# A change to a kernel

A Trainium2 kernel in Tile. Each change is traced through the code before it is run; then its result is given, and at the end why.

## The inputs

The reference program's inputs, by name, type and shape:

~~~text
x: float32 [8, 256, 256]
ctx_1024: float32 [8, 77, 256]
fside_BxS2_0: float32 [8, 77]
mask_BxS2_bk0: bool [8, 77]
g_xattn: float32 [4]
g_ffn: float32 [4]
L0_xattn_Wq: float32 [256, 256]
L0_xattn_bq: float32 [256]
L0_xattn_Wk: float32 [256, 256]
L0_xattn_bk: float32 [256]
L0_xattn_Wv: float32 [256, 256]
L0_xattn_bv: float32 [256]
L0_ffn_gate_w: float32 [8, 256]
L0_ffn_gate_bias: float32 [8]
L0_ffn_w1: float32 [8, 256, 256]
L0_ffn_w3: float32 [8, 256, 256]
L0_ffn_w2: float32 [8, 256, 256]
L0_ffn_sw1: float32 [512, 256]
L0_ffn_sw3: float32 [512, 256]
L0_ffn_sw2: float32 [256, 512]
L1_xattn_Wq: float32 [256, 256]
L1_xattn_Wk: float32 [256, 256]
L1_xattn_Wv: float32 [256, 256]
L1_xattn_Wo: float32 [256, 256]
L1_ffn_centroids: float32 [8, 256]
L1_ffn_ln_g: float32 [8, 256]
L1_ffn_ln_b: float32 [8, 256]
L1_ffn_w1: float32 [8, 256, 1024]
L1_ffn_b1: float32 [8, 1024]
L1_ffn_w2: float32 [8, 1024, 256]
L1_ffn_b2: float32 [8, 256]
L2_xattn_ln_x_g: float32 [256]
L2_xattn_ln_x_b: float32 [256]
L2_xattn_ln_l_g: float32 [256]
L2_xattn_ln_l_b: float32 [256]
L2_xattn_q_gamma: float32 [64]
L2_xattn_k_gamma: float32 [64]
L2_xattn_W_q: float32 [256, 256]
L2_xattn_W_kv: float32 [256, 512]
L2_xattn_W_out: float32 [256, 256]
L2_xattn_b_out: float32 [256]
L2_ffn_Ws1: float32 [256, 128]
L2_ffn_Ws2: float32 [128, 256]
L2_ffn_W1: float32 [8, 256, 128]
L2_ffn_W2: float32 [8, 128, 256]
L2_ffn_Wr: float32 [256, 8]
L3_xattn_Wq: float32 [256, 256]
L3_xattn_bq: float32 [256]
L3_xattn_Wkv: float32 [256, 512]
L3_xattn_bkv: float32 [512]
L3_xattn_Wp: float32 [256, 256]
L3_xattn_bp: float32 [256]
L3_ffn_Wg: float32 [256, 8]
L3_ffn_bg: float32 [8]
L3_ffn_We: float32 [8, 256, 256]
L3_ffn_be: float32 [8, 256]
~~~

## The kernel

This version passes the check below. Parts that the changes do not touch are left out, as marked.

~~~python
from contextlib import ExitStack
import concourse.bass as bass
import concourse.tile as tile
from concourse import mybir
from concourse.bass_types import dram_disjoint_views
from concourse.masks import make_identity
from concourse._compat import with_exitstack
F32 = mybir.dt.float32
AF = mybir.ActivationFunctionType
ALU = mybir.AluOpType
AX = mybir.AxisListType
P = 128
B, S, S2, D = 8, 256, 77, 256
NT = B * S // P
NB = 4
TB = NT // NB
E = 8
EPS = 1e-5
NEG = -3.0e38
CAP = 384
SLOTS = E * CAP
FAR = 16384.0
TILES0 = (2 * B * S - E) // P + E + 1
COLS = {}
# ... lines 25 to 32 left out
NCOLS = _n
ROWS = {}
# ... lines 35 to 41 left out
NROWS = _n
def skewed(works):
    live = []
    works = iter(works)
    more = True
    while more or live:
        new = next(works, None) if more else None
        if new is None:
            more = False
        else:
            live[:0] = new if isinstance(new, list) else [new]
        for w in list(live):
            if next(w, "end") == "end":
                live.remove(w)
def rounds_later(n, work):
    for _ in range(n):
        yield
    yield from work
@with_exitstack
def tile_gated_blocks(ctx: ExitStack, tc: tile.TileContext, a, out):
    nc = tc.nc
    const = ctx.enter_context(tc.tile_pool(name="const", bufs=1))
    wpool = ctx.enter_context(tc.tile_pool(name="w", bufs=2))
    act = ctx.enter_context(tc.tile_pool(name="act", bufs=2))
    small = ctx.enter_context(tc.tile_pool(name="small", bufs=4))
    ps2 = ctx.enter_context(tc.tile_pool(name="ps2", bufs=2, space=bass.MemoryType.PSUM))
    ps1 = ctx.enter_context(tc.tile_pool(name="ps1", bufs=4, space=bass.MemoryType.PSUM))
    def two_banks(name):
        return ps2.tile([P, 2, 512], F32, tag="two", name=name)
    def one_bank(name):
        return ps1.tile([P, 512], F32, tag="one", name=name)
    x = [const.tile([P, D], F32, tag=f"x{t}", name=f"x{t}") for t in range(NT)]
    x_in = a["x"].rearrange("b (s p) d -> (b s) p d", p=P)
    x_out = out.rearrange("b (s p) d -> (b s) p d", p=P)
    rows = const.tile([P, NROWS], F32, tag="rows", name="rows")
    nc.sync.dma_start(out=rows, in_=a["rows"].partition_broadcast(P))
    for t in range(TB):
        nc.sync.dma_start(out=x[t], in_=x_in[t])
    cols = const.tile([P, NCOLS], F32, tag="cols", name="cols")
    nc.sync.dma_start(out=cols, in_=a["cols"])
    ctxT = const.tile([P, 2, B * S2], F32, tag="ctxT", name="ctxT")
    nc.sync.dma_start(out=ctxT, in_=a["ctxT"])
    wexp = wpool.tile([P, 8192], F32, tag="wexp", bufs=1, name="wexp")
    def load_attn_weights(layer):
        w = wpool.tile([P, 2, 1024], F32, tag="wattn", bufs=1, name=f"wattn{layer}")
        src = a[f"wattn{layer}"]
        nc.sync.dma_start(out=w[:, :, : src.shape[2]], in_=src)
        return w
    wattn0 = load_attn_weights(0)
    for t in range(TB, NT):
        nc.sync.dma_start(out=x[t], in_=x_in[t])
    gatew = const.tile([P, 4, 2, E], F32, tag="gatew", name="gatew")
    nc.sync.dma_start(out=gatew, in_=a["gatew"])
    ebias = const.tile([E, D], F32, tag="ebias", name="ebias")
    nc.sync.dma_start(out=ebias, in_=a["ebias"])
    ident = const.tile([P, P], F32, tag="ident", name="ident")
    make_identity(nc, ident)
    eps = const.tile([P, 1], F32, tag="eps", name="eps")
    nc.gpsimd.memset(eps, EPS)
    eps2 = const.tile([P, 1], F32, tag="eps2", name="eps2")
    nc.gpsimd.memset(eps2, EPS * EPS)
    desc = const.tile([P, 1, E], F32, tag="desc", name="desc")
    for e in range(E):
        nc.gpsimd.memset(desc[:, :, e : e + 1], float(E - e))
    head8 = const.tile([P, 8], F32, tag="head8", name="head8")
# ... lines 107 to 115 left out
    head4 = const.tile([P, 4], F32, tag="head4", name="head4")
# ... lines 117 to 119 left out
    ones_f = act.tile([P, P], F32, tag="sq", name="ones_f")
    nc.gpsimd.memset(ones_f, 1.0)
    ones = const.tile([P, P], BF16, tag="ones", name="ones")
# ... lines 123 to 127 left out
    before = const.tile([P, P], BF16, tag="before", name="before")
    nc.gpsimd.tensor_copy(before, ones_f)
    first_place = const.tile([P, 1, E], F32, tag="first_place", name="first_place")
    for e in range(E):
        nc.gpsimd.memset(first_place[:, :, e : e + 1], float(e * CAP))
    numbers = const.tile([P, TILES0, 1], F32, tag="numbers", name="numbers")
    for i in range(TILES0):
        nc.gpsimd.memset(numbers[:, i : i + 1, :], float(i))
    up_to = const.tile([P, E, E], F32, tag="up_to", name="up_to")
# ... lines 137 to 139 left out
    dram = ctx.enter_context(tc.tile_pool(name="dram", bufs=1, space=bass.MemoryType.DRAM))
    sorted_in = dram.tile([SLOTS, D], F32, tag="sorted_in", name="sorted_in")
    sorted_out = dram.tile([SLOTS + 1, D], F32, tag="sorted_out", name="sorted_out")
    scattered = dram_disjoint_views(sorted_in[:, :], NT)
    plain_in = dram.tile([NT * P, D], F32, tag="plain_in", name="plain_in")
    zeros = act.tile([P, 1, D], F32, tag="sq", name="zeros")
    nc.gpsimd.memset(zeros, 0.0)
    sorted0_in = dram.tile([TILES0 * P, D], F32, tag="sorted0_in", name="sorted0_in")
    sorted0_out = dram.tile([TILES0 * P, D], F32, tag="sorted0_out", name="sorted0_out")
    scattered0 = dram_disjoint_views(sorted0_in[:, :], 2 * NT)
    w0up = wexp
    for e in range(0, E, 2):
        nc.sync.dma_start(
            out=w0up[:, e * 1024 : (e + 2) * 1024], in_=a["w0up"][:, e * 1024 : (e + 2) * 1024]
        )
    w0down = act.tile([P, E * 512], F32, tag="h", name="w0down")
    shared0 = [act.tile([P, 1024], F32, tag="vl", name=f"shared0_{i}") for i in range(2)]
    shared0 += [act.tile([P, 512], F32, tag="oT", name=f"shared0_{i}") for i in (2, 3)]
    off = 0
    for w in shared0:
        nc.sync.dma_start(out=w, in_=a["w0s"][:, off : off + w.shape[1]])
        off += w.shape[1]
    nc.sync.dma_start(out=w0down, in_=a["w0down"])
    for rows_, n in ((sorted0_in, TILES0), (sorted_in, SLOTS // P)):
        nc.sync.dma_start(
            out=rows_.rearrange("(n p) d -> p n d", p=P), in_=zeros.to_broadcast([P, n, D])
        )
    nc.sync.dma_start(out=sorted_out[SLOTS : SLOTS + 1, :], in_=zeros[:1, 0, :])
    def col(name, i=0, n=P):
        return cols[:n, COLS[name] + i : COLS[name] + i + 1]
    def row(name, n=P):
        lo, hi = ROWS[name]
        return rows[:n, lo:hi]
    th = const.tile([P, 8], F32, tag="th", name="th")
    nc.scalar.activation(th, row("g"), AF.Tanh)
    def add_scaled(t, y, scale):
        nc.vector.scalar_tensor_tensor(x[t], y, scale, x[t], ALU.mult, ALU.add)
    def moments(src, n, np_=P, name=""):
        mv = small.tile([P, 8, 2], F32, tag="mv", name=f"mv{name}")
        for j in range(n):
            st = small.tile([P, 6], F32, tag="st", name=f"st{name}_{j}")
            nc.vector.bn_stats(st[:np_], src(j))
            nc.vector.bn_aggr(mv[:np_, j, :], st[:np_])
        return mv
    def scales(mv, n, np_=P, times=1, name=""):
        sd = small.tile([P, 8], F32, tag="sd", name=f"sd{name}")
        add, scale = (eps, 1.0) if times == 1 else (eps2, 1.0 + EPS)
        nc.scalar.activation(
            sd[:np_, :n], mv[:np_, :n, 1], AF.Sqrt, bias=add[:np_], scale=scale
        )
        rs = small.tile([P, 8], F32, tag="rs", name=f"rs{name}")
        nc.vector.reciprocal(rs[:np_, :n], sd[:np_, :n])
        return rs
    def normalize(src, dst, n, np_=P, times=1, name=""):
        mv = moments(src, n, np_, name)
        rs = scales(mv, n, np_, times, name)
        for j in range(n):
            nc.vector.tensor_scalar(
                dst(j), src(j), mv[:np_, j, 0:1], rs[:np_, j : j + 1], ALU.subtract, ALU.mult
            )
        return mv, rs
    def norm_block(blk, name, times=1):
        xn = act.tile([P, TB, D], F32, tag="xn", name=f"xn_{name}_{blk}")
        normalize(
            lambda j: x[blk * TB + j], lambda j: xn[:, j, :], TB, P, times, f"{name}_{blk}"
        )
        return xn
    def transposed(src, name):
        pt = two_banks(f"pt_{name}")
        for c in range(2):
            for j in range(TB):
                nc.tensor.transpose(
                    pt[:, c, j * P : (j + 1) * P], src[:, j, c * P : (c + 1) * P], ident
                )
        return pt
    def to_features(xn, name):
        pt = transposed(xn, name)
        xT = act.tile([P, 2, 512], F32, tag="xT", bufs=4, name=f"xT_{name}")
        nc.scalar.copy(xT[:, 0, :], pt[:, 0, :])
        nc.vector.tensor_copy(xT[:, 1, :], pt[:, 1, :])
        return xT
    def context_keys(w, bias, name):
        kT = act.tile([P, 2, B * S2], F32, tag="kT", bufs=1, name=f"kT_{name}")
        half = B * S2 // 2
        for c in range(2):
            pk = two_banks(f"pk_{name}_{c}")
            for n in range(2):
                for dc in range(2):
                    nc.tensor.matmul(
                        pk[:, n, :half],
                        w[:, dc, 256 + c * P : 256 + (c + 1) * P],
                        ctxT[:, dc, n * half : (n + 1) * half],
# ... lines 232 to 235 left out
            if bias is None:
                nc.vector.tensor_copy(dst, pk[:, :, :half])
            else:
                nc.vector.tensor_scalar(dst, pk[:, :, :half], col(bias, c), None, ALU.add)
        return kT
    def context_values(w, bias, heads, name):
        hd = D // heads
        v = act.tile([S2, B, heads, hd + 1], F32, tag="v", bufs=1, name=f"v_{name}")
# ... lines 244 to 262 left out
    def queries(w, xT, finish, name):
        qT = act.tile([P, 2, 512], F32, tag="features", bufs=3, name=f"qT_{name}")
        pq = two_banks(f"pq_{name}")
        for c in range(2):
            for dc in range(2):
                nc.tensor.matmul(
                    pq[:, c, :], w[:, dc, c * P : (c + 1) * P], xT[:, dc, :],
                    start=(dc == 0), stop=(dc == 1),
                )
            finish(qT[:, c, :], pq[:, c, :], c)
        return qT
    def project_out(b, av, w, gate, name):
        oT = act.tile([P, 2, S], F32, tag="oT", name=f"oT_{name}_{b}")
# ... lines 276 to 286 left out
    def attention0():
# ... lines 288 to 291 left out
        def work(b, qT):
            q0 = (b % 2) * 2
            ps = one_bank(f"s_L0_{b}")
            psv = ps[:, : 2 * S2].rearrange("p (j k) -> p j k", k=S2)
            for j in range(2):
                for c in range(2):
                    nc.tensor.matmul(
                        psv[:, j, :],
                        qT[:, c, (q0 + j) * P : (q0 + j + 1) * P],
                        kT[:, c, b * S2 : (b + 1) * S2],
                        start=(c == 0),
                        stop=(c == 1),
                    )
            m = small.tile([P, 16, 1], F32, tag="m", name=f"m_L0_{b}")
            nc.vector.tensor_reduce(m[:, :2, :], psv, AX.X, ALU.max)
            sp = act.tile([P, 16, S2], F32, tag="sp", bufs=3, name=f"sp_L0_{b}")
            nc.vector.tensor_tensor(
                sp[:, :2, :], psv, m[:, :2, :].to_broadcast([P, 2, S2]), ALU.subtract
            )
            yield
            pt = one_bank(f"spt_L0_{b}")
            for j in range(2):
                nc.tensor.transpose(pt[:S2, j * P : (j + 1) * P], sp[:, j, :], ident)
            pT = act.tile([S2, 2 * P], F32, tag="kd", name=f"pT_L0_{b}")
            nc.scalar.activation(pT, pt[:S2, : 2 * P], AF.Exp)
            yield
            for j in range(2):
                t = 2 * b + j
                av = one_bank(f"av_L0_{t}")
                nc.tensor.matmul(
                    av[:, : D + 1], pT[:, j * P : (j + 1) * P], v[:, b, 0, :], start=True, stop=True
                )
                rec = small.tile([P, 1], F32, tag="rec0", name=f"rec_L0_{t}")
                nc.vector.reciprocal(rec, av[:, D : D + 1])
                nc.vector.tensor_scalar(rec, rec, gate, None, ALU.mult)
                add_scaled(t, av[:, :D], rec)
        def works():
            for blk in range(NB):
                xT = to_features(norm_block(blk, "A0"), f"A0_{blk}")
                qT = queries(
                    w, xT,
                    lambda o, i, c: nc.vector.tensor_scalar(o, i, col("L0_bq", c), None, ALU.add),
                    f"L0_{blk}",
                )
                for b in (2 * blk, 2 * blk + 1):
                    yield work(b, qT)
        skewed(works())
    def attention16(layer, w, gate, kbias, vbias, q_finish, key_bias, out_bias, after=None,
                    arrive=None, meanwhile=iter(())):
        L = f"L{layer}"
        qTs = {}
        def block(blk):
            if arrive is not None:
                arrive(blk)
            xn = norm_block(blk, f"A{layer}")
            yield
            if out_bias is not None:
                for t in range(blk * TB, (blk + 1) * TB):
                    nc.gpsimd.tensor_tensor(x[t], x[t], out_bias, ALU.add)
            xT = to_features(xn, f"A{layer}_{blk}")
            yield
            qTs[blk] = queries(w, xT, q_finish, f"{L}_{blk}")
        first = block(0)
        for step in (meanwhile, first, meanwhile, first):
            next(step, None)
        kT = context_keys(w, kbias, L)
        v = act.tile([S2, B, 8, 48], F32, tag="v", bufs=1, name=f"v_{L}")
        nc.gpsimd.memset(v[:, :, :, 16:32], 0.0)
        for b in range(B):
            pv = one_bank(f"pv_{L}_{b}")
            for dc in range(2):
                nc.tensor.matmul(
                    pv[:S2, :D], ctxT[:, dc, b * S2 : (b + 1) * S2], w[:, dc, 512:768],
# ... lines 365 to 377 left out
        def block_keys(b):
            kd = act.tile([P, 2, 4, S2], F32, tag="kd", name=f"kd_{L}_{b}")
            for c in range(2):
                nc.gpsimd.tensor_tensor(
                    kd[:, c],
                    kT[:, c : c + 1, b * S2 : (b + 1) * S2].to_broadcast([P, 4, S2]),
                    head4.unsqueeze(2).to_broadcast([P, 4, S2]),
                    ALU.mult,
                )
            return kd
        def scores(t, qT, kd):
            b, j = t // 2, t % TB
            sp = act.tile([P, 16, S2], F32, tag="sp", bufs=3, name=f"sp_{L}_{t}")
            m = small.tile([P, 16, 1], F32, tag="m", name=f"m_{L}_{t}")
            for c in range(2):
# ... lines 393 to 401 left out
                psv = ps[:, :, : 4 * S2].rearrange("p a (h k) -> p a h k", k=S2)
                spc = sp[:, 8 * c : 8 * c + 8, :]
                spv = spc.rearrange("p (a h) k -> p a h k", a=2)
                mc = m[:, 8 * c : 8 * c + 8, :]
# ... lines 406 to 414 left out
                else:
# ... lines 416 to 421 left out
                    nc.gpsimd.tensor_tensor(spc, spc, mc.to_broadcast([P, 8, S2]), ALU.subtract)
            return sp
        def weights(sp, t):
            z = small.tile([P, 16, 1], F32, tag="m", name=f"z_{L}_{t}")
            for c in range(2):
                spc = sp[:, 8 * c : 8 * c + 8, :]
                zc = z[:, 8 * c : 8 * c + 8, :]
                nc.scalar.activation(spc, spc, AF.Exp)
                nc.vector.tensor_reduce(zc, spc, AX.X, ALU.add)
                nc.vector.reciprocal(zc, zc)
                nc.gpsimd.tensor_tensor(spc, spc, zc.to_broadcast([P, 8, S2]), ALU.mult)
        def turned(sp, pT, t):
            j = t % 2
            for g in range(4):
                pt = one_bank(f"spt_{L}_{t}_{g}")
                for i in range(4):
                    nc.tensor.transpose(pt[:S2, i * P : (i + 1) * P], sp[:, 4 * g + i, :], ident)
                nc.scalar.copy(
                    pT[:, 4 * g : 4 * g + 4, j * P : (j + 1) * P],
                    pt[:S2, :].rearrange("p (h q) -> p h q", q=P),
                )
        pTs = {}
        def work(t, qT, kd):
            b = t // 2
            sp = scores(t, qT, kd)
            yield
            weights(sp, t)
            yield
            if t % 2 == 0:
                pTs[b] = act.tile([S2, 16, S], F32, tag="h", name=f"pT_{L}_{b}")
            turned(sp, pTs[b], t)
            yield
            if t % 2 == 0:
                return
            av = one_bank(f"av_{L}_{b}")
            for c in range(2):
                for i in range(2):
                    for g in range(4):
                        pair = 4 * c + g
                        nc.tensor.matmul(
                            av[32 * g : 32 * g + 32, c * S : (c + 1) * S],
                            v[:, b, pair, 16 * i : 16 * i + 32],
                            pTs[b][:, 2 * pair + i, :],
                            start=(i == 0),
                            stop=(i == 1),
                            tile_position=(0, 32 * g),
                        )
            yield from project_out(b, av, w, gate, L)
        def works():
            next(first, None)
            for blk in range(NB):
                for t in range(blk * TB, (blk + 1) * TB):
                    if t % 2 == 0:
                        kd = block_keys(t // 2)
                    new = [work(t, qTs[blk], kd)]
                    if t % TB == 1 and blk + 1 < NB:
                        new.append(block(blk + 1))
                    if t % TB == 3 and after is not None and blk > 0:
                        new = [rounds_later(1, after(blk - 1))] + new
                    yield new
            if after is not None:
                for _ in range(4):
                    yield iter(())
                yield after(NB - 1)
        skewed(works())
    def rms_scales(ss, np_, n, name):
        nc.scalar.activation(ss[:np_, :n], ss[:np_, :n], AF.Sqrt, scale=1.0 / 64.0)
        nc.vector.tensor_scalar(ss[:np_, :n], ss[:np_, :n], 1e-8, None, ALU.max)
        nc.vector.reciprocal(ss[:np_, :n], ss[:np_, :n])
    def context2():
        w = load_attn_weights(2)
        half = B * S2 // 2
        kept = const.tile([P, B, S2], mybir.dt.uint8, tag="kept", name="kept")
        nc.sync.dma_start(
            out=kept.rearrange("p b k -> p (b k)"), in_=a["mask"].partition_broadcast(P)
        )
        away = const.tile([P, B, S2], F32, tag="away", name="away")
        nc.vector.tensor_scalar(away, kept, 1.0, -NEG, ALU.subtract, ALU.mult)
        bout = const.tile([P, D], F32, tag="bout", name="bout2")
        nc.vector.tensor_scalar(bout, row("L2_bout"), th[:, 2:3], None, ALU.mult)
        cx = act.tile([S2, B, D], F32, tag="h", name="cx")
        nc.sync.dma_start(out=cx, in_=a["ctx"])
        normalize(lambda b: cx[:, b, :], lambda b: cx[:, b, :], B, S2, 1, "cx")
        cxT = act.tile([P, 2, B * S2], F32, tag="kT", bufs=1, name="cxT")
        for c in range(2):
            pt = two_banks(f"pt_cx_{c}")
            for b in range(B):
                nc.tensor.transpose(
                    pt[:, b // 4, (b % 4) * S2 : (b % 4 + 1) * S2],
                    cx[:, b, c * P : (c + 1) * P],
                    ident[:S2, :S2],
                )
            nc.vector.tensor_scalar(
                cxT[:, c, :].rearrange("p (n k) -> p n k", k=half), pt[:, :, :half],
                col("L2_xg", c), col("L2_xb", c), ALU.mult, ALU.add,
            )
        vc = act.tile([S2, B, D], F32, tag="v", bufs=1, name="vc")
        ssc = small.tile([P, 32], F32, tag="ss", name="ssc")
        for b in range(B):
            pk = one_bank(f"pk_cx_{b}")
            for dc in range(2):
                nc.tensor.matmul(
                    pk[:S2, :], cxT[:, dc, b * S2 : (b + 1) * S2], w[:, dc, 256:768],
                    start=(dc == 0), stop=(dc == 1),
                )
            nc.vector.tensor_copy(cx[:, b, :], pk[:S2, :D])
            nc.scalar.copy(vc[:, b, :], pk[:S2, D:])
            sq = act.tile([P, 512], F32, tag="sq", name=f"sq_cx_{b}")
            nc.scalar.activation(sq[:S2, :D], pk[:S2, :D], AF.Square)
            nc.vector.tensor_reduce(
                ssc[:S2, 4 * b : 4 * b + 4], sq[:S2, :D].rearrange("p (h d) -> p h d", d=64),
                AX.X, ALU.add,
            )
        rms_scales(ssc, S2, 32, "cx")
        cxv = cx.rearrange("p b (h d) -> p (b h) d", d=64)
        nc.vector.tensor_tensor(
            cxv, cxv, ssc[:S2, :].unsqueeze(2).to_broadcast([S2, 32, 64]), ALU.mult
        )
        kcT = act.tile([P, 2, B * S2], F32, tag="kT", bufs=1, name="kcT")
        for c in range(2):
            pt = two_banks(f"pt_kc_{c}")
            for b in range(B):
                nc.tensor.transpose(
                    pt[:, b // 4, (b % 4) * S2 : (b % 4 + 1) * S2],
                    cx[:, b, c * P : (c + 1) * P],
                    ident[:S2, :S2],
                )
            nc.vector.tensor_scalar(
                kcT[:, c, :].rearrange("p (n k) -> p n k", k=half), pt[:, :, :half],
                col("L2_kg"), None, ALU.mult,
            )
        return w, kcT, vc, away, bout
    def attention2(w, kcT, vc, away, bout):
        gate = th[:, 2:3]
        chunks = ((0, S2), (S2, P), (S2 + P, P))
        n_keys = S2 + S
        def scores(t, qT, kT):
            b, j = t // 2, t % TB
            sp = act.tile([P, 4, n_keys], F32, tag="sp", bufs=3, name=f"sp_L2_{t}")
            m = small.tile([P, 16, 1], F32, tag="m", name=f"m_L2_{t}")
            z = small.tile([P, 16, 1], F32, tag="m", name=f"z_L2_{t}")
            for c in range(2):
                ps = two_banks(f"s_L2_{t}_{c}")
                for h in range(2):
                    nc.tensor.matmul(
                        ps[:, h, :n_keys],
                        qT[h * 64 : (h + 1) * 64, c, j * P : (j + 1) * P],
                        kT[h * 64 : (h + 1) * 64, c, b % 2, :],
                        start=True, stop=True,
                    )
                nc.vector.tensor_tensor(
                    ps[:, :, :S2], ps[:, :, :S2], away[:, b : b + 1, :].to_broadcast([P, 2, S2]),
                    ALU.add,
                )
                mc = m[:, 2 * c : 2 * c + 2, :]
                nc.vector.tensor_reduce(mc, ps[:, :, :n_keys], AX.X, ALU.max, negate=True)
                for h in range(2):
                    i = 2 * c + h
                    nc.scalar.activation(
                        sp[:, i, :], ps[:, h, :n_keys], AF.Exp, bias=m[:, i, :],
                        accum_out=z[:, i, :],
                    )
            return sp, z
        def weights(sp, z):
            nc.vector.reciprocal(z[:, :4, :], z[:, :4, :])
            for c in range(2):
                nc.gpsimd.tensor_tensor(
                    sp[:, 2 * c : 2 * c + 2, :], sp[:, 2 * c : 2 * c + 2, :],
                    z[:, 2 * c : 2 * c + 2, :].to_broadcast([P, 2, n_keys]), ALU.mult,
                )
        def turned(sp, pT, t):
            j = t % 2
            for ck, (k0, kn) in enumerate(chunks):
                pt = one_bank(f"spt_L2_{t}_{ck}")
                for h in range(4):
                    nc.tensor.transpose(
                        pt[:kn, h * P : (h + 1) * P], sp[:, h, k0 : k0 + kn], ident
                    )
                nc.scalar.copy(
                    pT[:kn, ck, :, j * P : (j + 1) * P],
                    pt[:kn, :].rearrange("p (h q) -> p h q", q=P),
                )
        pTs = {}
        def work(t, qT, kT, vl):
            b = t // 2
            sp, z = scores(t, qT, kT)
            yield
            weights(sp, z)
            yield
            if t % 2 == 0:
                pTs[b] = act.tile([P, 3, 4, S], F32, tag="h", name=f"pT_L2_{b}")
            turned(sp, pTs[b], t)
            yield
            if t % 2 == 0:
                return
            av = one_bank(f"av_L2_{b}")
            for c in range(2):
                for ck, (k0, kn) in enumerate(chunks):
                    for i in range(2):
                        f = slice(c * P + 64 * i, c * P + 64 * i + 64)
                        nc.tensor.matmul(
                            av[64 * i : 64 * i + 64, c * S : (c + 1) * S],
                            vc[:, b, f] if ck == 0 else vl[:, (b % 2) * 2 + ck - 1, f],
                            pTs[b][:kn, ck, 2 * c + i, :],
                            start=(ck == 0),
                            stop=(ck == 2),
                            tile_position=(0, 64 * i),
                        )
            yield from project_out(b, av, w, gate, "L2")
        made = {}
        def block(blk):
            xn = norm_block(blk, "A2", 2)
            yield
            for t in range(blk * TB, (blk + 1) * TB):
                nc.gpsimd.tensor_tensor(x[t], x[t], bout, ALU.add)
            pt = transposed(xn, f"A2_{blk}")
            lnT = act.tile([P, 2, 512], F32, tag="xT", bufs=4, name=f"lnT_{blk}")
# ... lines 639 to 646 left out
            vl = act.tile([P, TB, D], F32, tag="vl", name=f"vl_{blk}")
            ss = small.tile([P, 32], F32, tag="ss", name=f"ss_{blk}")
            for j in range(TB):
# ... lines 650 to 661 left out
                sq = act.tile([P, 512], F32, tag="sq", name=f"sq_{blk}_{j}")
                nc.scalar.activation(sq, pq[:, 0, :], AF.Square)
                nc.scalar.copy(vl[:, j, :], pq[:, 1, :D])
                nc.vector.tensor_reduce(
                    ss[:, 8 * j : 8 * j + 8], sq.rearrange("p (h d) -> p h d", d=64),
# ... lines 667 to 676 left out
            qT = act.tile([P, 2, 512], F32, tag="features", bufs=3, name=f"qT_L2_{blk}")
# ... lines 678 to 680 left out
            for c in range(2):
                nc.gpsimd.tensor_copy(
                    kT[:, c, :, :S2],
                    kcT[:, c, 2 * blk * S2 : (2 * blk + 2) * S2].rearrange(
                        "p (b k) -> p b k", k=S2
                    ),
# ... lines 687 to 693 left out
            for c in range(2):
# ... lines 695 to 697 left out
                )
            made[blk] = (qT, kT, vl)
        def works():
            first, second = block(0), block(1)
            for step in (first, first, second, first, second, first, first, first):
                next(step, None)
            yield second
            for blk in range(NB):
                for t in range(blk * TB, (blk + 1) * TB):
                    new = [work(t, *made[blk])]
                    if t % TB == 2 and blk + 2 < NB:
                        new.append(block(blk + 2))
                    yield new
        skewed(works())
# ... lines 712 to 724 left out
    def rt(name, n=E):
        return small.tile([P, NT, n], F32, tag=f"route{n}", bufs=8 if n == E else 8, name=name)
    def rt16(name):
        return small.tile([P, NT, E], BF16, tag="route16", bufs=1, name=name)
    def over_experts(v):
        return v.to_broadcast([P, NT, E])
    def first_best(s, name):
        best = rt(f"best_{name}", 1)
        nc.vector.tensor_reduce(best, s, AX.X, ALU.max)
        hot = rt(f"hot_{name}")
        nc.vector.tensor_tensor(hot, s, over_experts(best), ALU.is_equal)
        nc.vector.tensor_tensor(hot, hot, desc.to_broadcast([P, NT, E]), ALU.mult)
        place = rt(f"place_{name}", 1)
        nc.vector.tensor_reduce(place, hot, AX.X, ALU.max)
        nc.vector.tensor_tensor(hot, hot, over_experts(place), ALU.is_equal)
        return best, hot
    def two_best(s, name):
        best1, hot1 = first_best(s, f"{name}_1")
        rest = rt(f"rest_{name}")
        nc.vector.scalar_tensor_tensor(rest, hot1, NEG, s, ALU.mult, ALU.add)
        best2, hot2 = first_best(rest, f"{name}_2")
        return best1, hot1, best2, hot2
    def softmax8(s, name):
        m = rt(f"sm_m_{name}", 1)
        nc.vector.tensor_reduce(m, s, AX.X, ALU.max)
        p = rt(f"sm_{name}")
        nc.vector.tensor_tensor(p, s, over_experts(m), ALU.subtract)
        nc.scalar.activation(p, p, AF.Exp)
        z = rt(f"sm_z_{name}", 1)
        nc.vector.tensor_reduce(z, p, AX.X, ALU.add)
        nc.vector.reciprocal(z, z)
        nc.vector.tensor_tensor(p, p, over_experts(z), ALU.mult)
        return p
    def gates_tile(layer):
        return const.tile([P, NT, E], F32, tag=f"gates{layer}", name=f"gates{layer}")
    def add_expert_bias(gates, name):
        for blk in range(NB):
# ... lines 762 to 766 left out
            gT = act.tile([E, 512], F32, tag="features", bufs=3, name=f"gT_{name}_{blk}")
# ... lines 768 to 775 left out
    def expert_weights(src, n, half=0):
        first = wexp[:, half * 4096 : half * 4096 + 2048]
        nc.sync.dma_start(out=first[:, :n], in_=src[:, :n])
        rest = wexp[:, half * 4096 + 2048 : half * 4096 + 4096]
        nc.sync.dma_start(out=rest[:, : src.shape[1] - n], in_=src[:, n:])
        return first, rest
    def down(blk, hT, nf, w2, gate, name):
        for j in range(TB):
            t = blk * TB + j
            py = one_bank(f"py_{name}_{t}")
            for f in range(nf):
                nc.tensor.matmul(
                    py[:, :D], hT[:, f, j * P : (j + 1) * P], w2[:, f, :],
                    start=(f == 0), stop=(f == nf - 1),
                )
            add_scaled(t, py[:, :D], gate(t))
    def experts0():
        tg = th[:, 4:5]
        xns, xTs = [], []
        for blk in range(NB):
            tag, bufs = ("xn", 2) if blk < 2 else ("sp", 3)
            xn = act.tile([P, TB, D], F32, tag=tag, bufs=bufs, name=f"xn_F0_{blk}")
            normalize(
                lambda j: x[blk * TB + j], lambda j: xn[:, j, :], TB, P, 1, f"F0_{blk}"
            )
            xns.append(xn)
            xTs.append(to_features(xn, f"F0_{blk}"))
        logits = routing_logits(0, xTs)
        rows1 = const.tile([P, NT, 1], I32, tag="rows1", name="rows1")
        rows2 = const.tile([P, NT, 1], I32, tag="rows2", name="rows2")
        gate1 = const.tile([P, NT, 1], F32, tag="gate01", name="gate01")
        gate2 = const.tile([P, NT, 1], F32, tag="gate02", name="gate02")
        owner = const.tile([1, 2, TILES0], I32, tag="owner", name="owner")
        def route():
# ... lines 810 to 817 left out
            seen = small.tile([P, NT + 1, E], BF16, tag="seen0", bufs=1, name="seen0")
# ... lines 819 to 837 left out
            part = small.tile([P, E, 1], F32, tag="part0", bufs=1, name="part0")
# ... lines 839 to 847 left out
            tiles = small.tile([P, E, 1], F32, tag="tiles0", bufs=1, name="tiles0")
            nc.vector.tensor_reduce(tiles, more, AX.X, ALU.add)
            sums = small.tile([P, E, E], F32, tag="sums0", bufs=1, name="sums0")
# ... lines 851 to 853 left out
            end = small.tile([P, E, 1], F32, tag="end0", bufs=1, name="end0")
# ... lines 855 to 868 left out
            over = act.tile([1, TILES0, E], F32, tag="sq", name="over0")
# ... lines 870 to 873 left out
            whose = small.tile([1, TILES0, 1], F32, tag="whose0", bufs=1, name="whose0")
# ... lines 875 to 889 left out
        hTs = act.tile([P, 2, 4, 512], F32, tag="h", name="hT_shared0")
# ... lines 891 to 913 left out
        def pair(k):
            rows_ = slice(2 * k * P, (2 * k + 2) * P)
            xs = act.tile([P, 2, D], F32, tag="sp", bufs=3, name=f"xs_F0_{k}")
            nc.sync.dma_start(
                out=xs, in_=sorted0_in[rows_, :].rearrange("(j p) d -> p j d", p=P)
            )
# ... lines 920 to 935 left out
            xT = act.tile([P, 2, 2, P], F32, tag="features", bufs=3, name=f"xT_F0_{k}")
# ... lines 937 to 948 left out
            h = act.tile([P, 2, D], F32, tag="kd", name=f"h_F0_{k}")
# ... lines 950 to 959 left out
            hT = act.tile([P, 2, 2, P], F32, tag="xT", bufs=4, name=f"hT_F0_{k}")
# ... lines 961 to 972 left out
            ys = act.tile([P, 2, D], F32, tag="xn", name=f"ys_F0_{k}")
            nc.scalar.copy(ys.rearrange("p j d -> p (j d)"), py)
            nc.sync.dma_start(
                out=sorted0_out[rows_, :].rearrange("(j p) d -> p j d", p=P), in_=ys
            )
# ... lines 978 to 981 left out
        def works():
            yield pair(0)
            next(shares[2], None)
            for k in range(1, TILES0 // 2):
                yield pair(k)
# ... lines 987 to 989 left out
        def gather(blk):
            for t in range(blk * TB, (blk + 1) * TB):
                for i, (rows_, _) in enumerate(sources):
                    nc.gpsimd.indirect_dma_start(
                        out=back[:, t, i, :], out_offset=None, in_=sorted0_out,
                        in_offset=bass.IndirectOffsetOnAxis(ap=rows_[:, t, :], axis=0),
                    )
        def arrive(blk):
            for t in range(blk * TB, (blk + 1) * TB):
                for i, (_, gate) in enumerate(sources):
                    add_scaled(t, back[:, t, i, :], gate[:, t, :])
            if 0 < blk < NB - 1:
                gather(blk + 1)
        def rest():
            gather(0)
            gather(1)
            next(shares[3])
            yield
            next(shares[3], None)
        return arrive, rest()
    def experts1():
        tg = th[:, 5:6]
        def rb(name, n=E, dtype=F32):
            return small.tile([P, TB, n], dtype, tag=f"rb{n}_{dtype}", bufs=6, name=name)
        gate = const.tile([P, NT, 1], F32, tag="gate1", name="gate1")
        place = const.tile([P, NT, 1], I32, tag="place1", name="place1")
        source = const.tile([P, NT, 1], I32, tag="source1", name="source1")
        hots = const.tile([P, NT, E], F32, tag="gates1", name="hots1")
        seen = const.tile([P, NT + 1, E], BF16, tag="seen1", name="seen1")
        nc.gpsimd.memset(seen[:, 0:1, :], 0.0)
        def route(blk):
            t0, t1 = blk * TB, (blk + 1) * TB
            xf = act.tile([P, TB, D], F32, tag="xn", name=f"xf_{blk}")
# ... lines 1023 to 1073 left out
            nc.vector.tensor_tensor(at, at, first_place.to_broadcast([P, TB, E]), ALU.add)
            nc.vector.tensor_tensor(at, at, hot, ALU.mult)
            own = rb(f"own_{blk}", 1)
            nc.vector.tensor_reduce(own, at, AX.X, ALU.add)
            nc.vector.tensor_copy(place[:, t0:t1, :], own)
            nc.vector.tensor_scalar(source[:, t0:t1, :], own, float(SLOTS), None, ALU.min)
            nc.vector.tensor_scalar(own, own, float(SLOTS), None, ALU.is_ge)
            nc.vector.tensor_tensor(own, own, gate[:, t0:t1, :], ALU.mult)
            nc.vector.tensor_tensor(hot, hot, own.to_broadcast([P, TB, E]), ALU.mult)
            for j in range(TB):
                nc.vector.tensor_scalar(
                    xf[:, j, :], xf[:, j, :], again[:, j : j + 1], None, ALU.mult
                )
                nc.gpsimd.indirect_dma_start(
                    out=scattered[t0 + j], in_=xf[:, j, :],
                    out_offset=bass.IndirectOffsetOnAxis(ap=place[:, t0 + j, :], axis=0),
                    in_offset=None,
                    bounds_check=SLOTS - 1, oob_is_err=False,
                )
            nc.sync.dma_start(
                out=plain_in[t0 * P : t1 * P, :].rearrange("(j p) d -> p j d", p=P), in_=xf
            )
        return route, lambda: sorted_experts1(gate, source, hots, seen)
    def sorted_experts1(gate, source, hots, seen):
        b2 = [act.tile([P, 4, D], F32, tag="vl", name=f"b2rows{i}") for i in range(2)]
        for i in range(2):
            nc.sync.dma_start(
                out=b2[i].rearrange("p e d -> p (e d)"),
                in_=a["b2"][i * 4 * D : (i + 1) * 4 * D].partition_broadcast(P),
            )
        pc = one_bank("pc_1")
        nc.tensor.matmul(pc[:, :E], ones, seen[:, NT, :], start=True, stop=True)
        most = small.tile([P, 1], F32, tag="most", name="most")
        nc.vector.tensor_reduce(most, pc[:, :E], AX.X, ALU.max)
        beyond = const.tile([P, 1], I32, tag="beyond", name="beyond")
        nc.vector.tensor_scalar(beyond, most, float(CAP), None, ALU.is_gt)
        weights = {}
        def load(e, part, half=None):
            at = 2 * (e % 2 if half is None else half) + part
            to = wexp[:, at * 2048 : (at + 1) * 2048]
            nc.sync.dma_start(out=to, in_=a["w1"][e][:, part * 2048 : (part + 1) * 2048])
            weights[e, part] = to
            return to
        def up(e, w1, xl, n, name):
            hT = act.tile([P, 8, 512], F32, tag="h", name=f"hT_{name}")
            for f in range(8):
                if f % 2 == 0:
                    pu = two_banks(f"pu_{name}_{f}")
                for dc in range(2):
# ... lines 1123 to 1130 left out
        def scaled(e, pt, n, name):
            xl = act.tile([P, 2, 512], F32, tag="features", bufs=3, name=f"xl_{name}")
            for c in range(2):
                nc.vector.tensor_scalar(
                    xl[:, c, :n], pt[:, c, :n],
                    col("L1_ln_g", 2 * e + c), col("L1_ln_b", 2 * e + c), ALU.mult, ALU.add,
                )
            return xl
        def leftovers():
            for blk in range(NB):
                xs = act.tile([P, TB, D], F32, tag="xn", name=f"xs_all_{blk}")
                nc.sync.dma_start(
                    out=xs,
                    in_=plain_in[blk * TB * P : (blk + 1) * TB * P, :].rearrange(
                        "(j p) d -> p j d", p=P
                    ),
                )
                xT = to_features(xs, f"all_{blk}")
                for e in range(E):
                    name = f"all_{e}_{blk}"
                    for part in range(2):
                        load(e, part, 1)
                    hT = up(
                        e, weights[e, 0].rearrange("p (c f) -> p c f", c=2),
                        scaled(e, xT, 512, name), 512, name,
                    )
                    w2 = weights[e, 1].rearrange("p (f d) -> p f d", d=D)
                    for j in range(TB):
                        t = blk * TB + j
                        py = one_bank(f"py_{name}_{t}")
                        for f in range(8):
                            nc.tensor.matmul(
                                py[:, :D], hT[:, f, j * P : (j + 1) * P], w2[:, f, :],
                                start=(f == 0), stop=(f == 7),
                            )
                        y = act.tile([P, D], F32, tag="sq", name=f"y_{name}_{t}")
                        nc.vector.tensor_tensor(y, py[:, :D], b2[e // 4][:, e % 4, :], ALU.add)
                        add_scaled(t, y, hots[:, t, e : e + 1])
        first = [load(0, part) for part in range(2)]
        context = context2()
        flag = nc.values_load(beyond[0:1, 0:1], min_val=0, max_val=1)
        with tc.If(flag > 0):
            leftovers()
        weights[0, 0], weights[0, 1] = first
        for part in range(2):
            load(1, part)
        nt = CAP // P
        def work(e):
            name = f"F1_{e}"
            xs = act.tile([P, nt, D], F32, tag="xT", bufs=4, name=f"xs_{name}")
            nc.sync.dma_start(
                out=xs,
                in_=sorted_in[e * CAP : (e + 1) * CAP, :].rearrange("(j p) d -> p j d", p=P),
            )
            pt = two_banks(f"pt_{name}")
            for c in range(2):
                for j in range(nt):
                    nc.tensor.transpose(
                        pt[:, c, j * P : (j + 1) * P], xs[:, j, c * P : (c + 1) * P], ident
                    )
            xl = scaled(e, pt, CAP, name)
            yield
            hT = up(e, weights[e, 0].rearrange("p (c f) -> p c f", c=2), xl, CAP, name)
            if e + 2 < E:
                load(e + 2, 0)
            yield
            w2 = weights[e, 1].rearrange("p (f d) -> p f d", d=D)
            ys = act.tile([P, nt, D], F32, tag="xn", name=f"ys_{name}")
            for j in range(nt):
                py = one_bank(f"py_{name}_{j}")
                for f in range(8):
                    nc.tensor.matmul(
                        py[:, :D], hT[:, f, j * P : (j + 1) * P], w2[:, f, :],
                        start=(f == 0), stop=(f == 7),
                    )
                nc.vector.tensor_tensor(ys[:, j, :], py[:, :D], b2[e // 4][:, e % 4, :], ALU.add)
            if e + 2 < E:
                load(e + 2, 1)
            nc.sync.dma_start(
                out=sorted_out[e * CAP : (e + 1) * CAP, :].rearrange("(j p) d -> p j d", p=P),
                in_=ys,
            )
        skewed(work(e) for e in range(E))
        for t in range(NT):
            if t % TB == 0:
                yts = act.tile([P, TB, D], F32, tag="xT", bufs=4, name=f"yts_{t // TB}")
            yt = yts[:, t % TB, :]
            nc.gpsimd.indirect_dma_start(
                out=yt, out_offset=None, in_=sorted_out,
                in_offset=bass.IndirectOffsetOnAxis(ap=source[:, t, :], axis=0),
            )
            add_scaled(t, yt, gate[:, t, :])
        return context
    def experts2():
        tg = th[:, 6:7]
        shared = act.tile([P, 512], F32, tag="kd", name="w2_shared")
        nc.sync.dma_start(out=shared, in_=a["w2s"])
        def split(up, down):
            return (
                up.rearrange("p (c f) -> p c f", c=2), down.rearrange("p (f d) -> p f d", d=D)
            )
        xTs = [to_features(norm_block(blk, "F2"), f"F2_{blk}") for blk in range(NB)]
        logits = rt("logits2")
        nc.vector.tensor_copy(logits, routing_logits(2, xTs))
        best1, hot1, best2, hot2 = two_best(logits, "F2")
        ratio = rt("ratio2", 1)
        nc.vector.tensor_tensor(ratio, best2, best1, ALU.subtract)
        nc.scalar.activation(ratio, ratio, AF.Exp)
        p1 = rt("p1_2", 1)
        nc.vector.tensor_scalar(p1, ratio, 1.0, None, ALU.add)
        nc.vector.reciprocal(p1, p1)
        nc.vector.tensor_tensor(ratio, ratio, p1, ALU.mult)
        nc.vector.tensor_tensor(hot1, hot1, over_experts(p1), ALU.mult)
        nc.vector.tensor_tensor(hot2, hot2, over_experts(ratio), ALU.mult)
        nc.vector.tensor_tensor(hot1, hot1, hot2, ALU.add)
        nc.vector.tensor_scalar(hot1, hot1, 1.0, None, ALU.is_ge)
        gates = gates_tile(2)
        nc.vector.tensor_scalar(gates, hot1, tg, None, ALU.mult)
        ones1 = small.tile([P, 1], F32, tag="ones1", name="ones1")
        nc.gpsimd.memset(ones1, 1.0)
        count = small.tile([P, 1], F32, tag="count", name="count")
# ... lines 1252 to 1254 left out
        some = small.tile([P, 1], mybir.dt.int32, tag="some", name="some")
        nc.vector.tensor_scalar(some[:1], pc[:1, :1], 0.0, None, ALU.is_gt)
        def work(blk, experts, name, w1, w2, gate):
            hT = act.tile([P, 8, 512], F32, tag="h", name=f"hT_{name}")
            for i, e in enumerate(experts):
                if i % 2 == 0:
                    pu = two_banks(f"pu_{name}_{i}")
                for dc in range(2):
                    nc.tensor.matmul(
                        pu[:, i % 2, :], w1[:, dc, e * P : (e + 1) * P], xTs[blk][:, dc, :],
                        start=(dc == 0), stop=(dc == 1),
                    )
                r = act.tile([P, 512], F32, tag="sq", name=f"r_{name}_{i}")
                nc.vector.tensor_scalar(r, pu[:, i % 2, :], 0.0, None, ALU.max)
                nc.scalar.activation(hT[:, i, :], r, AF.Square)
            yield
            for i, e in enumerate(experts):
                down(
                    blk, hT[:, i : i + 1, :], 1, w2[:, e : e + 1, :],
                    lambda t: gate(t, e), f"{name}_{i}",
                )
# ... lines 1276 to 1288 left out
    def experts3():
# ... lines 1290 to 1298 left out
        _, hot1, _, hot2 = two_best(p, "F3")
# ... lines 1300 to 1305 left out
        nc.vector.tensor_scalar(z, z, tg, None, ALU.mult)
        nc.vector.tensor_tensor(gates, gates, over_experts(z), ALU.mult)
        add_expert_bias(gates, "F3")
        for t in range(NT):
            for e in range(0, E, 2):
                py = one_bank(f"py_F3_{t}_{e}")
                for dc in range(2):
                    nc.tensor.matmul(
                        py,
                        xTs[t // TB][:, dc, (t % TB) * P : (t % TB + 1) * P],
                        wv[dc][:, e * D : (e + 2) * D],
                        start=(dc == 0),
                        stop=(dc == 1),
                    )
                for i in range(2):
                    add_scaled(t, py[:, i * D : (i + 1) * D], gates[:, t, e + i : e + i + 1])
            nc.sync.dma_start(out=x_out[t], in_=x[t])
    attention0()
    wattn1 = load_attn_weights(1)
    arrive, meanwhile = experts0()
    route1, run1 = experts1()
    attention16(
        1, wattn1, th[:, 1:2], None, None,
        lambda o, i, c: nc.scalar.mul(o, i, 0.25), "fside", None, route1,
        arrive, meanwhile,
    )
    attention2(*run1())
    wattn3 = load_attn_weights(3)
    experts2()
    bp = const.tile([P, D], F32, tag="bout", name="bout3")
    nc.vector.tensor_scalar(bp, row("L3_bp"), th[:, 3:4], None, ALU.mult)
    attention16(
        3, wattn3, th[:, 3:4], "L3_bk", "L3_bv",
        lambda o, i, c: nc.vector.tensor_scalar(o, i, col("L3_bq", c), 0.25, ALU.add, ALU.mult),
        None, bp,
    )
    experts3()
def _layout(i):
    import numpy as np
    def split(w):
        return w.reshape(-1, P, w.shape[-1]).transpose(1, 0, 2)
    def flat(*ws):
        return np.concatenate([split(w).reshape(P, -1) for w in ws], axis=1)
    def features(v):
        return v.reshape(-1, P).T
    def twice(v):
        return np.concatenate([v, v]).reshape(P, 1)
    a = {}
    a["x"] = i["x"]
    ctx = i["ctx_1024"]
    a["ctx"] = ctx.transpose(1, 0, 2)
# ... lines 1357 to 1391 left out
    a["w1"] = np.stack([flat(i["L1_ffn_w1"][e], i["L1_ffn_w2"][e]) for e in range(E)])
    a["b2"] = i["L1_ffn_b2"].reshape(-1)
    a["w2"] = flat(
        np.concatenate(list(i["L2_ffn_W1"]), axis=1), np.concatenate(list(i["L2_ffn_W2"]), axis=0)
# ... lines 1396 to 1426 left out
def kernel(**inputs):
# ... lines 1428 to 1434 left out
    args = {
        n: nc.dram_tensor(
# ... lines 1437 to 1440 left out
    out = nc.dram_tensor("out_0_dram", (B, S, D), F32, kind="ExternalOutput").ap()
# ... lines 1442 to 1446 left out
~~~

## The check

Each version is built for the chip and then run in the instruction-level simulator with its race detector on. The run must end, and the outputs must be finite and agree with the reference within bounds. A version can fail by a data race, a semaphore race, a deadlock, NaN or inf, wrong values, a read of memory that it has not written, or a refusal by the build. The simulator fills memory that was never written with NaN and refuses most reads of bytes that still belong to an earlier tile. Tile gives a tile its slot at its first write; tiles of one tag take their slots in the order in which the code first writes them, while other ready work may be reordered; a deadlock over slots is found when the kernel is built. The race detector takes semaphore waits and drains, with what follows from them, as order. Queue order serves between TensorE's matmuls and transposes, except in the row-tile case below; on another engine it does not order a compute instruction's write after an earlier compute instruction's read, whatever the distance. It also counts as data races, when nothing orders them, two engines on one PSUM bank and 32-partition quadrant, reads included; two matmuls from different row tiles of one tiling mode into one bank and quadrant; and two Pool instructions in which different Q7 cores both read or both write the same 16 partitions, the cores being counted from each operand's start partition. A wait on an engine's compute instruction covers its earlier compute instructions. Most reads of SBUF or PSUM bytes last written under another tensor's name are refused, padding included.

## Change 1, to the kernel above

~~~diff
--- before.py
+++ after.py
@@ -337,7 +337,7 @@
                     yield work(b, qT)
         skewed(works())
     def attention16(layer, w, gate, kbias, vbias, q_finish, key_bias, out_bias, after=None,
-                    arrive=None, meanwhile=iter(())):
+                    arrive=None, meanwhile=iter(()), beside=iter(())):
         L = f"L{layer}"
         qTs = {}
         def block(blk):
@@ -480,8 +480,10 @@
                         new = [rounds_later(1, after(blk - 1))] + new
                     yield new
             if after is not None:
-                for _ in range(4):
+                for _ in range(2):
                     yield iter(())
+                yield beside
+                yield iter(())
                 yield after(NB - 1)
         skewed(works())
     def rms_scales(ss, np_, n, name):
@@ -489,7 +491,8 @@
         nc.vector.tensor_scalar(ss[:np_, :n], ss[:np_, :n], 1e-8, None, ALU.max)
         nc.vector.reciprocal(ss[:np_, :n], ss[:np_, :n])
     def context2():
-        w = load_attn_weights(2)
+        w = act.tile([P, 2, 512], F32, tag="vl", name="wkv2")
+        nc.sync.dma_start(out=w, in_=a["wattn2"][:, :, 256:768])
         half = B * S2 // 2
         kept = const.tile([P, B, S2], mybir.dt.uint8, tag="kept", name="kept")
         nc.sync.dma_start(
@@ -502,6 +505,7 @@
         cx = act.tile([S2, B, D], F32, tag="h", name="cx")
         nc.sync.dma_start(out=cx, in_=a["ctx"])
         normalize(lambda b: cx[:, b, :], lambda b: cx[:, b, :], B, S2, 1, "cx")
+        yield
         cxT = act.tile([P, 2, B * S2], F32, tag="kT", bufs=1, name="cxT")
         for c in range(2):
             pt = two_banks(f"pt_cx_{c}")
@@ -515,13 +519,14 @@
                 cxT[:, c, :].rearrange("p (n k) -> p n k", k=half), pt[:, :, :half],
                 col("L2_xg", c), col("L2_xb", c), ALU.mult, ALU.add,
             )
+        yield
         vc = act.tile([S2, B, D], F32, tag="v", bufs=1, name="vc")
         ssc = small.tile([P, 32], F32, tag="ss", name="ssc")
         for b in range(B):
             pk = one_bank(f"pk_cx_{b}")
             for dc in range(2):
                 nc.tensor.matmul(
-                    pk[:S2, :], cxT[:, dc, b * S2 : (b + 1) * S2], w[:, dc, 256:768],
+                    pk[:S2, :], cxT[:, dc, b * S2 : (b + 1) * S2], w[:, dc, :],
                     start=(dc == 0), stop=(dc == 1),
                 )
             nc.vector.tensor_copy(cx[:, b, :], pk[:S2, :D])
@@ -532,6 +537,8 @@
                 ssc[:S2, 4 * b : 4 * b + 4], sq[:S2, :D].rearrange("p (h d) -> p h d", d=64),
                 AX.X, ALU.add,
             )
+            if b % 2 == 1:
+                yield
         rms_scales(ssc, S2, 32, "cx")
         cxv = cx.rearrange("p b (h d) -> p (b h) d", d=64)
         nc.vector.tensor_tensor(
@@ -550,8 +557,10 @@
                 kcT[:, c, :].rearrange("p (n k) -> p n k", k=half), pt[:, :, :half],
                 col("L2_kg"), None, ALU.mult,
             )
-        return w, kcT, vc, away, bout
-    def attention2(w, kcT, vc, away, bout):
+        of_context2.append((kcT, vc, away, bout))
+    of_context2 = []
+    def attention2(w):
+        kcT, vc, away, bout = of_context2[0]
         gate = th[:, 2:3]
         chunks = ((0, S2), (S2, P), (S2 + P, P))
         n_keys = S2 + S
@@ -1095,7 +1104,9 @@
             )
         return route, lambda: sorted_experts1(gate, source, hots, seen)
     def sorted_experts1(gate, source, hots, seen):
-        b2 = [act.tile([P, 4, D], F32, tag="vl", name=f"b2rows{i}") for i in range(2)]
+        b2 = [
+            act.tile([P, 4, D], F32, tag="sp", bufs=3, name=f"b2rows{i}") for i in range(2)
+        ]
         for i in range(2):
             nc.sync.dma_start(
                 out=b2[i].rearrange("p e d -> p (e d)"),
@@ -1167,7 +1178,6 @@
                         nc.vector.tensor_tensor(y, py[:, :D], b2[e // 4][:, e % 4, :], ALU.add)
                         add_scaled(t, y, hots[:, t, e : e + 1])
         first = [load(0, part) for part in range(2)]
-        context = context2()
         flag = nc.values_load(beyond[0:1, 0:1], min_val=0, max_val=1)
         with tc.If(flag > 0):
             leftovers()
@@ -1220,7 +1230,6 @@
                 in_offset=bass.IndirectOffsetOnAxis(ap=source[:, t, :], axis=0),
             )
             add_scaled(t, yt, gate[:, t, :])
-        return context
     def experts2():
         tg = th[:, 6:7]
         shared = act.tile([P, 512], F32, tag="kd", name="w2_shared")
@@ -1327,9 +1336,10 @@
     attention16(
         1, wattn1, th[:, 1:2], None, None,
         lambda o, i, c: nc.scalar.mul(o, i, 0.25), "fside", None, route1,
-        arrive, meanwhile,
+        arrive, meanwhile, context2(),
     )
-    attention2(*run1())
+    run1()
+    attention2(load_attn_weights(2))
     wattn3 = load_attn_weights(3)
     experts2()
     bp = const.tile([P, D], F32, tag="bout", name="bout3")
~~~

### Trace

1. The diff, hunk by hunk.
 - `attention16` gains `beside=iter(())`.
 - The tail of its `works()` changes from four `yield iter(())` to two, then `yield beside`, then one more, then `yield after(NB - 1)`.
 - `context2` loads `wkv2`, [P, 2, 512] in tag `vl`, from `a["wattn2"][:, :, 256:768]`, in place of the full `wattn` tile.
 - `context2` becomes a generator, with yields after `normalize`, after `cxT`, and after each odd `b`. Its matmul operand becomes `w[:, dc, :]`.
 - It appends `(kcT, vc, away, bout)` to the list `of_context2`, and `attention2(w)` reads element 0.
 - `b2rows0/1` move from `vl` to `sp` with bufs=3.
 - The `context = context2()` call and `return context` go.
 - The final calls become `context2()` as an argument, then `run1()`, then `attention2(load_attn_weights(2))`.

2. Python mechanics. Could the name `of_context2` be unbound when the generator runs? `of_context2 = []` executes at function level, directly after the `def`, and `context2()` is called far below. Its body starts only at the first `next`. `skewed` wraps a generator that is not a list as `[new]`, and `next(w, "end")` gives None at a bare yield, so the generator stays live until it finishes. `while more or live` keeps stepping after `works` is exhausted, so the append happens before `attention16` returns. Layer 3 passes no `after`, so the default `beside` is never touched.

3. Rounds by hand, calling Rn the round that starts work(n) for the last tiles.
 - R14: scores(14), with `block_keys(7)` emitted just before. R15: scores(15), weights(14).
 - R16 (empty yield): turned(14) creates `pT_L1_7`; weights(15).
 - R17 (empty yield): turned(15).
 - R18: `beside` is at the front and emits wkv2, kept, away, bout, cx and the normalization. Then work(15) emits its `av_L1_7` matmuls and starts `project_out`.
 - R19: the `cxT` chunk. R20: `after(3)` enters at the front, then vc, ssc and b = 0, 1.
 - R21, R22, R23: b = 2,3, then 4,5, then 6,7. R24: rms, kcT and the append.
 `after(3)` still enters at R20, as with four empty rounds. No stage of route(3) moves earlier than x of block 3.

4. Tag `h`, two slots. Does `cx` take the slot of a pT that still has to be read? The order is pT_L1_6, pT_L1_7, cx. cx replaces pT_L1_6, whose last reader is work(13)'s av: scores R13, weights R14, turned R15, av R16. That is two rounds before cx at R18. pT_L1_7 sits in the other slot, written in R16 and R17 and read in R18. The next `h` tile is an `hT` of `sorted_experts1`, after cx's last transpose in R24. No wait points at a later instruction here.

5. Tag `kT`, one slot, where a late reader could be a deadlock. `cxT` is first written in R19. The printed reader of `kT_L1` is `block_keys`, last for b = 7 before R14. `scores` has omitted lines 393 to 401, but its last call is in R15, so even a read there precedes cxT. `kcT` then needs cxT released: the last read is the matmul of b = 7 in R23, and kcT is written in R24. kcT lives until attention2's blocks, and the printed `sorted_experts1` takes no `kT` tile.

6. Tag `v`, one slot, is the tightest place. `vc` is first written by `nc.scalar.copy(vc[:, b, :], ...)` in R20. `v_L1` is read by `v[:, b, pair, 16 * i : 16 * i + 32]` for b = 7 in R18. Within R18 `beside` comes first, but that chunk touches only cx, away and bout. Had vc been in the first chunk, its slot would have depended on later-written matmuls; the two yields put it two rounds past them. Omitted `project_out` receives `av`, `w` and `gate`, not `v`.

7. Tag `vl`, two slots. shared0_0 and shared0_1 come first, then wkv2. Are the shared weights finished? `rest()` advances `shares[3]` twice and attention16 advances `meanwhile` twice before its keys, so that generator is stepped to the same point as before, well ahead of R18. Which lines of the shares read them is omitted. Then vl_0 takes the other slot, and vl_1 replaces wkv2, whose last read is in R23. wkv2 is 2*512*4 = 4096 B, equal to the [P, 1024] tiles of the tag.

8. Tag `sp`, three slots. b2rows is 4096 B against 16*77*4 = 4928 B and 4*333*4 = 5328 B already there, so the tag does not grow. b2rows0/1 follow sp_L1_15, whose slots are released after the transposes. Between b2rows and their last reader in `work(7)` of F1, does anything allocate `sp`? The printed users are pairs of F0, the three attentions and F0 norms; `leftovers`, `up` (partly omitted), `scaled` and `work` use xn, xT, features, h, sq.

9. Values of the operands. Old `w[:, dc, 256:768]` and new `w[:, dc, :]` name the same DRAM columns, since the load copied `src` from column 0. All 512 columns of both dc are written by the one DMA before the first pk matmul. Output `pk[:S2, :]` is 512 fp32, one bank. The Trainium skill's PSUM page allows exactly that per matmul. attention2's `w` is now loaded whole after `run1()` into the single `wattn` slot; wattn1's last user is `project_out` for b = 7, emitted earlier. `_layout`, which fixes the width of wattn2, is partly omitted, but both slices were already taken from it.

10. Small tiles and PSUM in the interleaving. `mv`, `sd`, `rs` of cx are consumed inside R18. ssc (`ss`, 4 slots) is live R20 to R24; the printed other users are attention2's blocks. Each two_banks tile of context2 is written and drained inside one chunk, and each pk_cx likewise: four banks serve two pk per round, less than the four of `turned`. Could `sq_cx_*` (2 slots, two per round) collide with a tile that route(3) holds over a yield? Lines 1023 to 1073 are omitted, so this cannot be settled; the printed part of route uses `xn` and `rb` tags. Two engines on a bank: `nc.vector.tensor_copy(cx..)` and `nc.scalar.copy(vc..)` both read pk as before, and Tile serializes same-bank pairs within a tensor.

11. The If. With `context2()` gone, `values_load` follows the two `load(0, part)` DMAs. Is anything prepared there still needed? `beyond` is written before it, and b2rows are DMAed before it. `leftovers` loads half 1, so `first` in half 0 survives. kcT, vc, away and bout are complete before the branch and are not touched inside it.

12. Const tiles. `away`, `kept` and `bout2` are written in R18. bout2 is read in attention2; bout3 shares the tag and comes after experts2. No other `bout` tile exists at R18, since layer 1 has `out_bias` None. `th[:, 2:3]` dates from the start.

13. Weighing. No printed line gives a cycle, a stale read or a changed value. The riskiest new access is the write of `vc` into the single `v` slot while layer 1 is finishing; it is closed by the `av` matmuls of work(15), emitted in R18, against vc in R20. What remains is the omitted part of route and its tiles in `sq` or `small`. The forecast is a pass.

Verdict before the run: it passes the check (chance of passing: 86 in 100).

### Result

The version passed the check.

## Why change 1 passed

A near version deadlocked:

~~~text
DeadlockException: Deadlock detected!
Tile bout3_9506 (needed by I-9507, InstTensorScalarPtr from kernel.py::1346) is waiting for a slot of tag 'bout' of pool 'const' (bufs=1); all of that tag's slots are held by bout2_3555.
Tile wattn2_7393 (needed by I-7394, InstDMACopy from kernel.py::88) is waiting for a slot of tag 'wattn' of pool 'w' (bufs=1); all of that tag's slots are held by wattn1_660.
Tile pT_L1_7_3649 (needed by I-3655, InstTensorCopy from kernel.py::439) is waiting for a slot of tag 'h' of pool 'act' (bufs=2); all of that tag's slots are held by cx_3557, pT_L1_6_3410.
[cut]
~~~

From that version to this one:

~~~diff
--- before.py
+++ after.py
@@ -481,7 +481,8 @@
                     yield new
             if after is not None:
+                for _ in range(2):
+                    yield iter(())
                 yield beside
-                for _ in range(3):
-                    yield iter(())
+                yield iter(())
                 yield after(NB - 1)
         skewed(works())
@@ -519,5 +520,4 @@
                 col("L2_xg", c), col("L2_xb", c), ALU.mult, ALU.add,
             )
-        yield
         yield
         vc = act.tile([S2, B, D], F32, tag="v", bufs=1, name="vc")
~~~

The weak point is tag `h`, two slots, while layer 1 is still finishing. `live[:0] = new` makes the newest work run first in a round. Counting the round of `work(n)`'s scores as Rn, `turned(14)` first writes `pT_L1_7` in R16, before the `av` matmuls of `work(13)` that last read `pT_L1_6`. So a third `h` tile that stays live like `cx` may not come between `pT_L1_6` and `pT_L1_7` here.

Here the loop `for _ in range(2):` with `yield iter(())`, placed before `yield beside`, puts `cx` in R18. `pT_L1_7` already has its slot, and `cx` gets the slot that `pT_L1_6` gave up after R16.

In the near version `yield beside` came first, in R16, so `cx` was written before `pT_L1_7`. The message shows this: `pT_L1_7` waits while `h` is held by `cx_3557, pT_L1_6_3410`. The likely rest of the cycle, cut from the message: the four `spt` tiles of `turned(14)` fill the four `one` banks, their copies wait for `pT_L1_7`, and `av_L1_6`, which would release `pT_L1_6`, needs one of those banks. The waits of `bout3` and `wattn2` are later work that likely follows from it. The rule comes from the check's text on slots and from the message.

On a chip. No chip run of this version is shown, and a pass in the simulator leaves that open.

The trace in hindsight. The forecast was right. Steps 3 and 4 decided it: the rounds by hand, then `pT_L1_7` in R16, the last read of `pT_L1_6` in R16, and `cx` in R18. No step's conclusion is false, but step 6 is wrong that the first chunk touches only `cx`, `away` and `bout`: it also writes `wkv2`, `kept` and the small tiles of `normalize`, none of them in tag `v`. Step 4 left the sharp edge unsaid: within R16, `turned(14)` runs before the `av` matmuls of `work(13)`, so a `cx` in that round closes a cycle. Step 6 named `v` as the tightest place; the near run's message points at `h`. Steps 7, 9 and 10 rested on left-out lines (users of `shared0`, `project_out`, `_layout`, part of `route`); the pass settles those doubts for the checker.

To carry over. When a generator is inserted into a newest-first round schedule, list for each tag it shares the order of first writes round by round, and check that the tile pushed behind it does not wait for a reader that the code writes later and that itself needs work waiting behind that tile, as `av_L1_6` likely needed one of the `one` banks.
